# A change to a kernel

A Trainium2 kernel in raw Bass. Each change is traced through the code before it is run; then its result is given, and at the end why.

## The inputs

From the reference program:

~~~python
kernel_name = 'mk_macaron_d1_jaxref_r8_ea59f0'
~~~

The reference program's inputs, by name, type and shape:

~~~text
L0_attn_hidden_states: float32 [8, 256, 256]
L0_attn_in_proj_w: float32 [1408, 256]
L0_attn_conv_w: float32 [512, 1, 4]
L0_attn_conv_b: float32 [512]
L0_attn_dt_proj_w: float32 [512, 128]
L0_attn_dt_proj_b: float32 [512]
L0_attn_A_log: float32 [512, 16]
L0_attn_D_param: float32 [512]
L0_attn_out_proj_w: float32 [256, 512]
L0_attn_ln1_w: float32 [256]
L0_attn_ln2_w: float32 [256]
L0_attn_gate_w: float32 [1024, 256]
L0_attn_up_w: float32 [1024, 256]
L0_attn_down_w: float32 [256, 1024]
L0_ffn_gate_w: float32 [256, 32]
L0_ffn_wg: float32 [32, 256, 96]
L0_ffn_wu: float32 [32, 256, 96]
L0_ffn_wd: float32 [32, 96, 256]
L0_ffn_sg: float32 [256, 192]
L0_ffn_su: float32 [256, 192]
L0_ffn_sd: float32 [192, 256]
~~~

## The kernel

This version passes the check below. Parts that the changes do not touch are left out, as marked.

~~~python
import concourse.bass as bass
from concourse import mybir
from contextlib import ExitStack
P = 128
SEQ, BATCH, DM = 256, 8, 256
KC = DM // P
EXPERTS, FEXP, TOPK, FSH = 32, 96, 6, 192
DI, NST, DXB, RANK, TAPS = 512, 16, 128, 128, 4
JC = DI // P
INTER = 1024
EPS = 1e-5
ROUTED = EXPERTS * FEXP // P
FFN_CHUNKS = ROUTED + -(-FSH // P)
MLP_CHUNKS = INTER // P
PARTS = 3
TT = SEQ // P
PAIRS = NST // 2
UNITS = JC * PAIRS
SCW = EXPERTS + 2
WSLOTS, MSLOTS, HSLOTS, USLOTS = 8, 3, 4, 3
SIDES, GUBS = 3, 3
TRIPLES, CSLOTS = ROUTED // 3, 3
RAWS, WAHEAD = 3, 3
ROUTE = (2, 3, 1, 3, 2, 2, 2, 4)
NORMS_OF = {"f1": ("ln1", "ln2a"), "f2": ("ln2", "ln1b")}
GROWS = {
# ... lines 27 to 60 left out
                "x_done": 1},
    "x": {"side_filled": 1, "x_padded": 1, "conv": 2 * TAPS, "x_tanh": 1, "x_done": 1},
    "split": {"side_filled": 1, "part_hi": 2, "part_rest": 1, "part_mid": 1, "part_lo": 1,
              "stacked": 16 * 4 * PARTS},
    "dt": {"side_filled": 1, "dt_pre": 4, "dt_exp": 1},
    "sp": {"dt_ln": 1, "dt_fix": 2, "decay_zero": 2},
    "sp_dt": {"dt_fix": 2},
    "sp_x": {"dtx": 1},
    "y0": {"y_init": JC},
    "ub": {"b_filled": 1, "decay": 2, "driven": 1},
    **{name: {"c_filled": 1, "scanned": 1, "read_out": 1, "y_sum": sums}
       for name, sums in (("unit_first", 0), ("unit", 1), ("unit_last", 3))},
# ... lines 73 to 75 left out
STARTS = {"x2_free": 16}
def kind_of(item):
# ... lines 78 to 95 left out
    return item[0]
def norm(which):
    return [("n1", which), ("n2", which), ("nm", which)]
def routing(call):
    return [("rt1", call)] + [("rq", call, i) for i in range(len(ROUTE))]
def items_of(t):
    if t < 0:
        return [("load", 0)] + norm("ln1") + routing("f1")
    mamba, mlp = 0 <= t - 1 < BATCH, 0 <= t - 2 < BATCH
    first, twin, second, own = t < BATCH - 1, t == 1, 3 <= t < BATCH, t >= BATCH - 1
    ready = (["f1"] if first else []) + (["f2"] if twin or second else [])
    hand = [("hx", call) for call in ready] + [("rt2", call) for call in ready]
    following = t == 0 or t + 2 < BATCH
    keep = [("keep",)] if second else []
    keep += [("load", 0)] if following else []
    norms = norm("lnA") + norm("rms1") if mamba else []
    project = ([("split", 0), ("x", 0), ("split", 1), ("x", 1), ("z", 0), ("split", 2), ("z", 1),
                ("dt", 0), ("dt", 1), ("sp",), ("sp_dt",), ("sp_x",), ("y0",)] if mamba else [])
    units = [(k, u) for u in range(UNITS) for k in ("ub", "unit")] if mamba else []
    last = [("yz",), ("outp",)] + norm("rms2") if mamba else []
    r0 = [("r0",)] if mamba else []
    r0 += [("again",)] if t < 2 else [("shift",)] if t < BATCH else []
    r0 += [("again_n",)] if 1 <= t < BATCH - 1 else []
    ln2 = norm("ln2") + routing("f2") if mlp and not own else []
    ln1 = norm("ln1") + routing("f1") if following else []
    if t == 0:
        ln1 = ln1[:1] + [("load", 1)] + ln1[1:] + norm("ln1b") + routing("f2")
    ahead = [(k, c) for c in range(MSLOTS) for k in ("mgn", "mdn")] if 0 <= t + 1 - 2 < BATCH else []
    ff = ffn_items(t)
    along = norms + project
    length = LENGTH if twin or first and second else SHORT
    scan = r0 + (merge(units, ln2 + ln1, length) if units else ln2 + ln1) + last
    if not mlp:
        return hand + keep + merge(ff[:-TAIL], along + scan, length) + ahead + ff[-TAIL:]
    if own:
        chain = mlp_items() + ahead + norm("ln2a") + routing("f1") + [("rt2", "f1"), ("hx", "f1")]
        if not mamba:
            return chain + ff
        return hand + keep + merge(chain, along, LENGTH) + merge(ff[:-TAIL], scan, LENGTH) + ff[-TAIL:]
    heavy = mlp_items() + ahead + ff
    return hand + heavy[:6] + keep + merge(heavy[6:-TAIL], along + scan, length) + heavy[-TAIL:]
LENGTH = {"n1": 3, "n2": 3, "nm": 2, "rq": 0.75, "split": 2.25, "x": 10.0, "z": 3,
          "dt": 3, "sp": 3, "sp_dt": 3, "sp_x": 2, "y0": 2,
          "ub": 2, "unit": 2, ("unit", UNITS - 1): 8, "rt1": 2,
          "yz": 3.9, "outp": 3, "g": 1.3, "u": 1.3, "down": 1.7, "gum": 1.7, "cmb": 0.2}
SHORT = {"n1": 3, "n2": 6.0, "nm": 2.0, "rq": 0.75, "split": 2.25, "x": 5, "z": 3,
          "dt": 3, "sp": 3, "sp_dt": 3, "sp_x": 2, "y0": 2,
          "ub": 2, "unit": 2, ("unit", UNITS - 1): 8, "rt1": 2,
          "yz": 3.9, "outp": 3, "g": 1.3, "u": 1.3, "down": 1.7, "gum": 1.7, "cmb": 0.2}
TAIL = 6
DLAG = 3
def merge(heavy, light, length):
    def starts(items):
        at, out = 0.0, []
        for it in items:
            out.append(at)
            at += length.get(it, length.get(it[0], 0.1))
        return [x / at for x in out]
    both = [(x, 0, i, it) for i, (x, it) in enumerate(zip(starts(heavy), heavy))]
    both += [(x, 1, i, it) for i, (x, it) in enumerate(zip(starts(light), light))]
    return [b[3] for b in sorted(both, key=lambda b: b[:3])]
def mlp_items():
    out = []
    for p in range(MLP_CHUNKS + 2):
        if p < MLP_CHUNKS:
            out.append(("gum", "mlp", p))
            if p + MSLOTS < MLP_CHUNKS:
                out.append(("mg", p + MSLOTS))
        if p >= 2:
            out.append(("down", "mlp", p - 2))
            if p - 2 + MSLOTS < MLP_CHUNKS:
                out.append(("md", p - 2 + MSLOTS))
    return out + [("end", "mlp")]
def last_in(slot):
    return slot + (FFN_CHUNKS - 1 - slot) // WSLOTS * WSLOTS
# ... lines 171 to 176 left out
        now, before = p < FFN_CHUNKS, 1 <= p <= FFN_CHUNKS
# ... lines 178 to 198 left out
LAG = {"n1": 0, "n2": 0, "nm": 3, "rq": 0, "split": 0, "x": 0, "z": 1, "dt": 0, "sp": 1, "sp_dt": 0,
       "sp_x": 0, "y0": 0, "ub": 0, "unit": 1, "rt1": 0, "outp": 4,
       "r0": 0, "yz": 0}
LATE = {"centered", "normed", "gated", "hidden", "m_hidden", "weighted", "residual", "x_hi", "x_split", "kept",
        "r_base", "routing", "comb_ready", "z_done", "padded", "conv", "x_done", "part_rest",
        "part_lo", "dt_fix", "dtx", "y_init", "decay_zero", "driven", "scanned", "read_out",
        "y_gated", "mixed", "y_sum", "w_split", "load_paced"} | {
            f"mlp_{w}{i}" for w in ("gu", "down") for i in range(MSLOTS)}
def late_order(items):
    out, held, left = [], None, 0
    for it in items:
        light = it[0] in LAG
        if held is not None and (light or left == 0):
            out.append(held)
            held = None
        if light and LAG[it[0]]:
            held, left = it, LAG[it[0]]
        else:
            out.append(it)
            left -= 1
    return out + ([held] if held is not None else [])
USES = {
    "side": {"n1c": [("centered", 1)], "n2": [("logged", 1)],
             "rt1": [("rt_exp", 1)], "rt2": [("comb_ready", 1)],
             "z": [("z_done", 1)], "x": [("x_padded", 1)],
             "x_first": [("x_padded", 1)], "split": [("part_rest", 1)],
             "dt": [("dt_pre", 4)], "ub": [("scanned", 1)],
             **{name: [("read_out", 1)] for name in ("unit_first", "unit", "unit_last")},
             "cmb": [("comb_copied", 1)],
             "outp": [("mixed", 2)]},
    "gub": {"g": [("gated", 1)], "u": [("u_copied", 1)], "gum": [("m_hidden", 1)]},
}
ENDED_BY = {"g": "by_g", "ub": "unit"}
BANKS = {"side": SIDES, "gub": GUBS}
# ... lines 233 to 235 left out
        self.before, self.base = [], []
# ... lines 237 to 261 left out
def macaron_kernel(nc, d):
    F32, F32R, BF16 = mybir.dt.float32, mybir.dt.float32r, mybir.dt.bfloat16
    ALU, ACT, AX = mybir.AluOpType, mybir.ActivationFunctionType, mybir.AxisListType
    times = [-1, 0, 1, 2, 3] + list(range(BATCH - 2, BATCH + 2))
    steps = [items_of(t) for t in times]
    LOOP = times.index(3)
    TURNS = BATCH - 2 - 3
# ... lines 269 to 271 left out
    with ctx:
        def sb(name, shape, dt=F32):
            return ctx.enter_context(nc.sbuf_tensor(name, shape, dt))
        def bank(name):
            return ctx.enter_context(nc.psum_tensor(name, [P, 512], F32))
        w_halves = nc.dram_tensor("w_halves", [FFN_CHUNKS, P, 2, 2, KC, P], F32, kind="Internal").ap()
# ... lines 278 to 280 left out
        PROJ = 2 * DI + DI + DXB + RANK
# ... lines 282 to 284 left out
        vecs = sb("vecs", [P, JC, 3 + TAPS])
# ... lines 286 to 291 left out
        sel_e = sb("sel_e", [PARTS * EXPERTS, TRIPLES * P], BF16)
# ... lines 293 to 306 left out
        comb = sb("comb", [PARTS * EXPERTS, 2 * SEQ], BF16)
        u_sb = [sb(f"u_sb{i}", [P, 2 * SEQ]) for i in range(USLOTS)]
        weight = [sb(f"weight{i}", [P, 2 * SEQ]) for i in range(CSLOTS)]
# ... lines 310 to 315 left out
        z2 = sb("z2", [P, JC, SEQ])
        xs = sb("xs", [P, JC, SEQ])
        dts = sb("dts", [P, JC, SEQ])
        dtx = sb("dtx", [P, JC, SEQ])
        y = xs
        rn = dts[:, 0:KC, :]
        bst = sb("bst", [PARTS * 32, JC, SEQ], BF16)
        cst = sb("cst", [PARTS * 32, 4, JC, SEQ], BF16)
        ring = sb("ring", [P, 4, 2, SEQ])
        ubuf = ring[:, :, :, :].rearrange("p a b s -> p (a b) s")[:, 0:JC, :]
        lbuf = ring[:, :, :, :].rearrange("p a b s -> p (a b) s")[:, JC:2 * JC, :]
        tmp = ring[:, 2, :, :]
        dtr = ring[:, 3, 1, :]
        ysum = ring[:, 3, :, :]
        xpad = ring[:, :, :, :].rearrange("p a b s -> p (a b s)")[
            :, 0:2 * (SEQ + TAPS - 1)].rearrange("p (h s) -> p h s", h=2)
        decays = sb("decays", [P, 2, 2, SEQ])
        decay = [decays[:, i, :, :] for i in range(2)]
        parts = decays[:, :, :, :].rearrange("p a h s -> p (a h s)").bitcast(BF16)[
            :, 0:PARTS * 2 * SEQ].rearrange("p (a h s) -> p a h s", a=PARTS, h=2)
        sc = sb("sc", [P, TT, SCW])
        rep = sb("rep", [P, TT, SCW])
        top8 = sb("top8", [P, TT, 8])
# ... lines 339 to 344 left out
        gub = [bank(f"gub{i}") for i in range(GUBS)]
        acc = [bank(f"acc{i}") for i in range(KC)]
        side = [bank(f"side{i}") for i in range(SIDES)]
        names = sorted({s for g in GROWS.values() for s in g})
        sem = {s: ctx.enter_context(nc.semaphore(s)) for s in names}
        w_mean = ctx.enter_context(nc.semaphore("w_mean"))
        consts = ctx.enter_context(nc.semaphore("consts"))
        w_small = ctx.enter_context(nc.semaphore("w_small"))
        w_mamba = ctx.enter_context(nc.semaphore("w_mamba"))
        w_ffn = [ctx.enter_context(nc.semaphore(f"w_ffn{i}")) for i in range(4)]
        a_exp = ctx.enter_context(nc.semaphore("a_exp"))
        a_ready = ctx.enter_context(nc.semaphore("a_ready"))
        zeroed = ctx.enter_context(nc.semaphore("zeroed"))
        SLICES = [(0, 2), (2, 8), (8, 16), (16, FFN_CHUNKS)]
        block = ctx.enter_context(nc.Block())
        class Step:
            def __init__(self, eng, n, turn):
                self.eng, self.n, self.turn = eng, n, turn
                self.at = led.before[n]
            def t(self):
                return times[self.n] if self.turn is None else self.turn + times[self.n]
            def value(self, s, v):
                if self.turn is None:
                    return v if v > 0 else None
                assert v > 0, s
                return self.turn * led.per_turn.get(s, 0) + v
            def count(self, s, item, k, back=0):
                return self.value(s, led.base[self.n].get(s, 0) + self.at[item].get(s, 0) + k - back)
            def prior(self, s):
                v = led.base[self.n].get(s, 0)
                return self.value(s, v) if v else None
            def use(self, pool, item, w=0):
                mine = led.uses[pool][self.n]
                return next(i for i, u in enumerate(mine) if u[0] == item and u[1] == w)
            def side_of(self, item, w=0):
                return side[self.use("side", item, w) % SIDES]
            def gub_of(self, item):
                return gub[self.use("gub", item) % GUBS]
            def last_use(self, pool, item, w=0):
                mine, back = led.uses[pool][self.n], BANKS[pool]
                local = self.use(pool, item, w)
                if local >= back:
                    it, _, s, k = mine[local - back]
                    it = (ENDED_BY.get(it[0], it[0]),) + it[1:]
                    return [(s, self.count(s, it, k))]
                ends = {u[2] for u in mine[-back:]} if self.n == LOOP else set()
                n = self.n - 1
                while n > 0 and len(led.uses[pool][n]) < back:
                    n -= 1
                ends |= {u[2] for u in led.uses[pool][n][-back:]} if n >= 0 else set()
                return [(s, self.prior(s)) for s in sorted(ends)]
        def walk(eng, do, late=False):
            for n, items in enumerate(steps):
                items = late_order(items) if late else items
                if n == LOOP:
                    with eng.Fori(0, TURNS) as turn:
                        s = Step(eng, n, turn)
                        for it in items:
                            do(s, it)
                else:
                    s = Step(eng, n, None)
                    for it in items:
                        do(s, it)
        def pair(b):
            return b[:, :].rearrange("p (h s) -> p h s", h=2)
        def twice(ap):
            return ap.unsqueeze(1).broadcast_to([P, 2, SEQ])
        @block.sync
        def _(sp):
            sp.dma_start(mean_w[:], d["mean_w"]).then_inc(w_mean, 16)
            def ffn_slice(i):
                lo, hi = SLICES[i]
                sp.dma_start(w_down[:, lo:hi, :], d["w_down"][:, lo:hi, :]).then_inc(w_ffn[i], 16)
            def do(s, it):
# ... lines 419 to 454 left out
                    sp.dma_start(wr[i][:].bitcast(F32), w_halves[c]).then_inc(sem[f"w_back{i}"], 16)
                if it[0] == "split":
                    sp.wait_ge(sem["part_lo"], s.count("part_lo", it, 1))
                    for q in range(4):
                        for a in range(PARTS):
                            rows = slice(32 * a, 32 * a + 32)
                            src = parts[32 * q:32 * q + 32, a, :, :]
                            if it[1] == 0:
                                dst, src = bst[rows, q, :], src[:, 0, :]
                            else:
                                j = 2 * (it[1] - 1)
                                dst = cst[rows, q, j:j + 2, :]
                            sp.dma_start(dst, src).then_inc(sem["stacked"], 16)
                if it[0] == "again":
                    if ("r0",) in s.at:
                        sp.wait_ge(sem["r_base"], s.count("r_base", ("r0",), 1))
# ... lines 471 to 487 left out
        def _(pe):
# ... lines 489 to 491 left out
            def glu_half(s, it, half):
                c = it[2]
                a, b = spans[s.n]
                out = s.gub_of(it)[:, a:b]
                w = wr[c % WSLOTS]
                for k in range(KC):
                    mm(out, w[:, 0, half, k, :], x_hi[:, k, a:b], start=(k == 0), stop=False)
                    mm(out, w[:, 0, half, k, :], x_lo[:, k, a:b], start=False, stop=False)
                    last = mm(out, w[:, 1, half, k, :], x_hi[:, k, a:b], start=False,
                              stop=(k == KC - 1))
                return last
            def do(s, it):
# ... lines 504 to 541 left out
                elif kind == "cmb":
# ... lines 543 to 545 left out
                        for call in ("f1", "f2"):
                            if ("rt2", call) in s.at:
                                pe.wait_ge(sem["comb_ready"], s.count("comb_ready", ("rt2", call), 1))
                    for over, least in s.last_use("side", it):
                        pe.wait_ge(sem[over], least)
                    mm(s.side_of(it)[:, a:b], sel_e[:, c * P:(c + 1) * P], comb[:, a:b],
                       start=True, stop=True).then_inc(sem["comb_filled"], 1)
                elif kind == "down":
                    _, call, c = it
# ... lines 555 to 563 left out
                        pe.wait_ge(sem["m_hidden"], s.count("m_hidden", ("gum", call, c), 1))
# ... lines 565 to 648 left out
                elif kind == "dt":
# ... lines 650 to 653 left out
                    for h in range(2):
                        j = 2 * it[1] + h
                        last = mm(b[:, h * SEQ:(h + 1) * SEQ], w_dt[:, j * P:(j + 1) * P], dtr,
                                  start=True, stop=True)
                    last.then_inc(sem["side_filled"], 1)
                elif kind in ("ub", "unit"):
                    u = it[1]
                    j, p = u // PAIRS, u % PAIRS
                    if kind == "ub" and u == 0:
                        pe.wait_ge(sem["stacked"], s.count("stacked", ("split", 2), 16 * 4 * PARTS))
                    for over, least in s.last_use("side", it):
                        pe.wait_ge(sem[over], least)
                    b = s.side_of(it)
                    for h in range(2):
# ... lines 668 to 671 left out
                        else:
                            last = mm(b[:, h * SEQ:(h + 1) * SEQ], sel_c[:, (n % 4) * P:(n % 4 + 1) * P],
                                      cst[:, n // 4, j, :], start=True, stop=True)
                    last.then_inc(sem["b_filled" if kind == "ub" else "c_filled"], 1)
                elif kind == "outp":
                    pe.wait_ge(sem["y_gated"], s.count("y_gated", ("yz",), 1))
                    for over, least in s.last_use("side", it):
                        pe.wait_ge(sem[over], least)
                    b = s.side_of(it)
                    for k in range(KC):
# ... lines 682 to 687 left out
        def _(act):
            A = nc.scalar.activation
# ... lines 690 to 692 left out
            def do(s, it):
# ... lines 694 to 702 left out
                elif kind == "cmb":
# ... lines 704 to 708 left out
                        act.wait_ge(sem["weighted"], s.count("weighted", of, 1))
                    elif (least := s.prior("weighted")) is not None:
                        act.wait_ge(sem["weighted"], least)
                    A(weight[c % CSLOTS][:, a:b], s.side_of(it)[:, a:b], ACT.Copy).then_inc(
                        sem["comb_copied"], 1)
                elif kind == "u":
                    c = it[2]
# ... lines 716 to 721 left out
                    A(u_sb[c % USLOTS][:, a:b], s.gub_of(it)[:, a:b], ACT.Copy).then_inc(sem["u_copied"], 1)
# ... lines 723 to 756 left out
                            act.wait_ge(sem["y_gated"], least)
# ... lines 758 to 762 left out
                        act.wait_ge(sem["y_sum"], least)
                    if (least := s.count("conv", it, 0)) is not None:
                        act.wait_ge(sem["conv"], least)
                    A(xpad[:, :, TAPS - 1:], pair(s.side_of(it)), ACT.Copy).then_inc(sem["x_padded"], 1)
                    act.wait_ge(sem["conv"], s.count("conv", it, 2 * TAPS))
                    act.wait_ge(sem["part_lo"], s.count("part_lo", ("split", it[1]), 1))
                    if (least := s.count("x_done", it, 0)) is not None:
                        act.wait_ge(sem["x_done"], least)
                    A(tmp[:], xs[:, 2 * it[1]:2 * it[1] + 2, :], ACT.Tanh).then_inc(sem["x_tanh"], 1)
                elif kind == "split":
                    act.wait_ge(sem["side_filled"], s.count("side_filled", it, 1))
                    if it[1] == 0 and (least := s.prior("scanned")) is not None:
                        act.wait_ge(sem["scanned"], least)
                    if it[1] == 0 and (least := s.prior("y_sum")) is not None:
                        act.wait_ge(sem["y_sum"], least)
                    if (least := s.count("stacked", it, 0)) is not None:
                        act.wait_ge(sem["stacked"], least)
                    b = pair(s.side_of(it))
                    if it[1] == 0:
                        A(dtr, b[:, 1, :], ACT.Copy).then_inc(sem["part_hi"], 1)
                        A(parts[:, 0, 0, :], b[:, 0, :], ACT.Copy).then_inc(sem["part_hi"], 1)
                        act.wait_ge(sem["part_rest"], s.count("part_rest", it, 1))
                        A(parts[:, 1, 0, :], tmp[:, 0, :], ACT.Copy).then_inc(sem["part_mid"], 1)
                    else:
                        for h in range(2):
                            A(parts[:, 0, h, :], b[:, h, :], ACT.Copy).then_inc(sem["part_hi"], 1)
                        act.wait_ge(sem["part_rest"], s.count("part_rest", it, 1))
                        A(parts[:, 1, :, :], tmp[:], ACT.Copy).then_inc(sem["part_mid"], 1)
                elif kind == "dt":
                    act.wait_ge(sem["side_filled"], s.count("side_filled", it, 1))
                    if it[1] == 0:
                        act.wait_ge(sem["conv"], s.count("conv", ("x", 1), 2 * TAPS))
                        if (least := s.prior("y_sum")) is not None:
                            act.wait_ge(sem["y_sum"], least)
                        if (least := s.prior("decay")) is not None:
                            act.wait_ge(sem["decay"], least)
                    b = pair(s.side_of(it))
                    for h in range(2):
                        j = 2 * it[1] + h
                        A(ubuf[:, j, :], b[:, h, :], ACT.Abs, bias=vecs[:, j, 1:2]).then_inc(sem["dt_pre"], 1)
                        A(dts[:, j, :], b[:, h, :], ACT.Relu, bias=vecs[:, j, 1:2]).then_inc(sem["dt_pre"], 1)
                    act.wait_ge(sem["dt_pre"], s.count("dt_pre", it, 4))
                    u = ubuf[:, 2 * it[1]:2 * it[1] + 2, :]
                    A(u, u, ACT.Exp, scale=-1.0).then_inc(sem["dt_exp"], 1)
                elif kind == "sp":
                    act.wait_ge(sem["dt_exp"], s.count("dt_exp", ("dt", 1), 1))
                    act.wait_ge(sem["x_done"], s.count("x_done", ("x", 1), 1))
                    act.wait_ge(sem["part_lo"], s.count("part_lo", ("split", 2), 1))
                    A(lbuf, ubuf, ACT.Ln, bias=1.0).then_inc(sem["dt_ln"], 1)
                elif kind == "ub":
                    u = it[1]
                    j, p = u // PAIRS, u % PAIRS
                    if u == 0:
                        act.wait_ge(sem["dt_fix"], s.count("dt_fix", ("sp_dt",), 2))
                        if s.n == 2:
                            act.wait_ge(a_ready, 1)
                    if u < 2:
                        act.wait_ge(sem["stacked"], s.count("stacked", ("split", 2), 16 * 4 * PARTS))
                        act.wait_ge(sem["decay_zero"], s.count("decay_zero", ("sp",), 2))
                    if (least := s.count("scanned", it, 1, back=2)) is not None:
                        act.wait_ge(sem["scanned"], least)
                    for h in range(2):
                        n = 2 * p + h
                        A(decay[u % 2][:, h, 1:SEQ], dts[:, j, 1:SEQ], ACT.Exp,
                          scale=a_neg[:, j, n:n + 1]).then_inc(sem["decay"], 1)
            walk(act, do)
        @block.vector
        def _(dve):
            v = nc.vector
            v.memset(x2kept[:], 0.0).then_inc(sem["x2_free"], STARTS["x2_free"])
            v.memset(eps_col[:], EPS).then_inc(zeroed, 1)
            v.memset(marks[:, :, 0:1], -1.0).then_inc(zeroed, 1)
            v.memset(marks[:, :, 1:2], -2.0).then_inc(zeroed, 1)
            dve.wait_ge(zeroed, 3)
            dve.wait_ge(a_exp, 1)
            v.tensor_scalar(a_neg[:], a_neg[:], -1.0, None, ALU.mult).then_inc(a_ready, 1)
            v.tensor_copy(sc[:, :, EXPERTS:SCW], marks[:]).then_inc(a_ready, 1)
            v.tensor_scalar(vecs[:, :, 2:], vecs[:, :, 2:], 0.5, None, ALU.mult).then_inc(a_ready, 1)
            dve.wait_ge(a_ready, 3)
            def do(s, it):
                kind = it[0]
# ... lines 844 to 846 left out
                    v.scalar_tensor_tensor(h, h, 1.0, b[:, 0:SEQ], ALU.add, ALU.mult).then_inc(sem["gated"], 1)
                    dve.wait_ge(sem["gated"], s.count("gated", it, 1))
                    v.tensor_tensor(h, h, b[:, SEQ:2 * SEQ], ALU.mult).then_inc(sem["m_hidden"], 1)
# ... lines 850 to 856 left out
                                           ALU.mult).then_inc(sem["gated"], 1)
# ... lines 858 to 911 left out
                            dve.wait_ge(sem["decay"], least)
# ... lines 913 to 935 left out
                            dve.wait_ge(sem["y_sum"], least)
# ... lines 937 to 941 left out
                            dve.wait_ge(sem["y_init"], least)
# ... lines 943 to 949 left out
                                                ALU.add).then_inc(sem["conv"], 1)
                            else:
                                dve.wait_ge(sem["conv"], s.count("conv", it, 2 * k + h - 1))
                                v.scalar_tensor_tensor(o, i, w, o, ALU.mult,
                                                       ALU.add).then_inc(sem["conv"], 1)
                    dve.wait_ge(sem["x_tanh"], s.count("x_tanh", it, 1))
                    o = xs[:, 2 * it[1]:2 * it[1] + 2, :]
                    v.scalar_tensor_tensor(o, tmp[:], 1.0, o, ALU.add, ALU.mult).then_inc(sem["x_done"], 1)
                elif kind == "split":
                    if it[1] == 0 and (least := s.prior("y_sum")) is not None:
                        dve.wait_ge(sem["y_sum"], least)
# ... lines 961 to 964 left out
                        dve.wait_ge(sem["x_done"], least)
                    v.tensor_tensor(tmp[:, 0:n, :], b[:, 0:n, :], parts[:, 0, 0:n, :],
                                    ALU.subtract).then_inc(sem["part_rest"], 1)
                    dve.wait_ge(sem["part_mid"], s.count("part_mid", it, 1))
                    v.tensor_tensor(parts[:, 2, 0:n, :], tmp[:, 0:n, :], parts[:, 1, 0:n, :],
                                    ALU.subtract).then_inc(sem["part_lo"], 1)
                elif kind == "sp":
                    dve.wait_ge(sem["stacked"], s.count("stacked", ("split", 2), 16 * 4 * PARTS))
                    for i in range(2):
                        v.memset(decay[i][:, :, 0:1], 0.0).then_inc(sem["decay_zero"], 1)
                    dve.wait_ge(sem["dt_exp"], s.count("dt_exp", ("dt", 1), 1))
                    if (least := s.prior("driven")) is not None:
                        dve.wait_ge(sem["driven"], least)
                    v.tensor_scalar(dtx[:], ubuf, 1.0, -1.0, ALU.add, ALU.add).then_inc(sem["dt_fix"], 1)
                    dve.wait_ge(sem["dt_fix"], s.count("dt_fix", it, 1))
                    v.tensor_tensor(dtx[:], ubuf, dtx[:], ALU.subtract).then_inc(sem["dt_fix"], 1)
                elif kind == "sp_dt":
                    dve.wait_ge(sem["dt_fix"], s.count("dt_fix", ("sp",), 2))
                    dve.wait_ge(sem["dt_ln"], s.count("dt_ln", ("sp",), 1))
                    v.tensor_tensor(dtx[:], dtx[:], lbuf, ALU.add).then_inc(sem["dt_fix"], 1)
                    dve.wait_ge(sem["dt_fix"], s.count("dt_fix", it, 1))
                    v.tensor_tensor(dts[:], dtx[:], dts[:], ALU.add).then_inc(sem["dt_fix"], 1)
                elif kind == "sp_x":
                    dve.wait_ge(sem["dt_fix"], s.count("dt_fix", ("sp_dt",), 2))
                    dve.wait_ge(sem["x_done"], s.count("x_done", ("x", 1), 1))
                    v.tensor_tensor(dtx[:], dts[:], xs[:], ALU.mult).then_inc(sem["dtx"], 1)
                elif kind == "y0":
                    dve.wait_ge(sem["dtx"], s.count("dtx", ("sp_x",), 1))
                    for j in range(JC):
                        v.tensor_scalar(y[:, j, :], xs[:, j, :], vecs[:, j, 0:1], None,
                                        ALU.mult).then_inc(sem["y_init"], 1)
                elif kind == "ub":
                    u = it[1]
                    j = u // PAIRS
                    if u == 0:
                        dve.wait_ge(sem["dtx"], s.count("dtx", ("sp_x",), 1))
                    dve.wait_ge(sem["b_filled"], s.count("b_filled", it, 1))
                    b = pair(s.side_of(it))
                    v.tensor_tensor(b, twice(dtx[:, j, :]), b, ALU.mult).then_inc(sem["driven"], 1)
                elif kind == "unit":
                    u = it[1]
                    w = ring[:, u % 3, :, :]
                    dve.wait_ge(sem["decay"], s.count("decay", ("ub", u), 2))
                    dve.wait_ge(sem["driven"], s.count("driven", ("ub", u), 1))
                    if u >= 3:
                        by = u - 3 if (u - 3) % PAIRS else u - 2
                        dve.wait_ge(sem["y_sum"], s.count("y_sum", ("unit", by), 1))
                    v.tensor_tensor_scan(w.rearrange("p h s -> p (h s)"),
                                         decay[u % 2][:, :, :].rearrange("p h s -> p (h s)"),
                                         s.side_of(("ub", u))[:, :],
                                         0.0, ALU.mult, ALU.add).then_inc(sem["scanned"], 1)
                    dve.wait_ge(sem["c_filled"], s.count("c_filled", it, 1))
                    dve.wait_ge(sem["scanned"], s.count("scanned", it, 1))
                    v.tensor_tensor(w, w, pair(s.side_of(it)), ALU.mult).then_inc(sem["read_out"], 1)
                elif kind == "yz":
                    dve.wait_ge(sem["y_sum"], s.count("y_sum", ("unit", UNITS - 1), 3))
                    dve.wait_ge(sem["z_done"], s.count("z_done", ("z", 1), 1))
                    v.tensor_tensor(y[:], y[:], z2[:], ALU.mult).then_inc(sem["y_gated"], 1)
                elif kind == "outp":
                    dve.wait_ge(sem["side_filled"], s.count("side_filled", it, 1))
                    dve.wait_ge(sem["r_base"], s.count("r_base", ("r0",), 1))
# ... lines 1026 to 1028 left out
            def route(s, it):
                E = EXPERTS
                out, piece = c3[it[1]], it[2]
                done = [0]
                def link(ins):
                    done[0] += 1
                    ins.then_inc(sem["routing"], 1)
                def settle():
                    dve.wait_ge(sem["routing"], s.count("routing", it, done[0]))
# ... lines 1038 to 1076 left out
        def _(pool):
            def do(s, it):
# ... lines 1079 to 1099 left out
                    pool.wait_ge(sem["u_copied"], s.count("u_copied", ("u", "ff", c), 1))
                    pool.wait_ge(sem["gated"], s.count("gated", ("by_g", "ff", c), 1))
# ... lines 1102 to 1107 left out
                    pool.wait_ge(sem["comb_copied"], s.count("comb_copied", ("cmb", "ff", c // 3), 1))
                    nc.gpsimd.tensor_tensor(h, h, weight[c // 3 % CSLOTS][:, a:b],
                                            ALU.mult).then_inc(sem["weighted"], 1)
                if it[0] == "unit" and it[1] % PAIRS:
# ... lines 1112 to 1114 left out
                    pool.wait_ge(sem["read_out"], s.count("read_out", it, 1))
                    if p == 1:
                        if j:
                            pool.wait_ge(sem["y_sum"], s.count("y_sum", it, 0))
                        add(ysum, ring[:, (u - 1) % 3], ring[:, u % 3], ALU.add).then_inc(sem["y_sum"], 1)
                    else:
                        pool.wait_ge(sem["y_sum"], s.count("y_sum", it, 0))
                        add(ysum, ysum, ring[:, u % 3], ALU.add).then_inc(sem["y_sum"], 1)
                    if p == PAIRS - 1:
                        pool.wait_ge(sem["y_sum"], s.count("y_sum", it, 1))
                        add(ysum[:, 0], ysum[:, 0], ysum[:, 1], ALU.add).then_inc(sem["y_sum"], 1)
                        if j == 0:
                            pool.wait_ge(sem["y_init"], s.count("y_init", ("y0",), JC))
                        pool.wait_ge(sem["y_sum"], s.count("y_sum", it, 2))
                        add(y[:, j], y[:, j], ysum[:, 0], ALU.add).then_inc(sem["y_sum"], 1)
            walk(pool, do, late=True)
def kernel(**inputs):
# ... lines 1132 to 1138 left out
    def feat(a):
        return c(a.reshape(a.shape[0] // P, P, a.shape[1]).transpose(1, 0, 2))
# ... lines 1141 to 1143 left out
    def by_quarter(a):
        return a.reshape(TRIPLES, 4, 3, 32, -1).transpose(0, 2, 1, 3, 4).reshape(EXPERTS * FEXP, -1)
    def columns(experts, shared):
        w = np.concatenate([by_quarter(experts.transpose(0, 2, 1)).T, shared,
                            np.zeros((DM, pad), np.float32)], axis=1)
        return w.reshape(KC, P, FFN_CHUNKS, P).transpose(2, 1, 0, 3)
    w_gu = np.stack([columns(g["ffn_wg"], g["ffn_sg"]), columns(g["ffn_wu"], g["ffn_su"])], axis=2)
    down = feat(np.concatenate([by_quarter(g["ffn_wd"]), g["ffn_sd"],
                                np.zeros((pad, DM), np.float32)]))
    def hidden_chunks(w):
        return w.reshape(MLP_CHUNKS, P, KC, P).transpose(0, 3, 2, 1)
# ... lines 1155 to 1168 left out
    vecs = np.concatenate([g["attn_D_param"][:, None], g["attn_dt_proj_b"][:, None],
                           g["attn_conv_b"][:, None], g["attn_conv_w"][:, 0, :]], axis=1)
# ... lines 1171 to 1175 left out
    sel_e = (k96 == f // 32).astype(bf)
# ... lines 1177 to 1189 left out
    d = {k: nc.dram_tensor(f"in_{k}", v.shape, _m.dt.from_np(v.dtype), kind="ExternalInput").ap()
         for k, v in arrays.items()}
    d["out"] = nc.dram_tensor("out", xt.shape, _m.dt.float32, kind="ExternalOutput").ap()
# ... lines 1193 to 1197 left out
~~~

## The check

Each version is built for the chip and then run in the instruction-level simulator with its race detector on. The run must end, and the outputs must be finite and agree with the reference within bounds. A version can fail by a data race, a semaphore race, a deadlock, NaN or inf, wrong values, a read of memory that it has not written, or a refusal by the build. The simulator fills memory that was never written with NaN and refuses most reads of bytes that still belong to an earlier tile.

## Change 1, to the kernel above

~~~diff
--- before.py
+++ after.py
@@ -61,12 +61,12 @@
                 "x_done": 1},
     "x": {"side_filled": 1, "x_padded": 1, "conv": 2 * TAPS, "x_tanh": 1, "x_done": 1},
     "split": {"side_filled": 1, "part_hi": 2, "part_rest": 1, "part_mid": 1, "part_lo": 1,
-              "stacked": 16 * 4 * PARTS},
+              "spread": 16, "stacked": 16 * PARTS},
     "dt": {"side_filled": 1, "dt_pre": 4, "dt_exp": 1},
-    "sp": {"dt_ln": 1, "dt_fix": 2, "decay_zero": 2},
+    "sp": {"dt_ln": 1, "dt_fix": 2},
     "sp_dt": {"dt_fix": 2},
     "sp_x": {"dtx": 1},
-    "y0": {"y_init": JC},
+    "y0": {"y_init": 1},
     "ub": {"b_filled": 1, "decay": 2, "driven": 1},
     **{name: {"c_filled": 1, "scanned": 1, "read_out": 1, "y_sum": sums}
        for name, sums in (("unit_first", 0), ("unit", 1), ("unit_last", 3))},
@@ -98,6 +98,15 @@
     return [("n1", which), ("n2", which), ("nm", which)]
 def routing(call):
     return [("rt1", call)] + [("rq", call, i) for i in range(len(ROUTE))]
+def unit_items():
+    out = []
+    for u in range(UNITS):
+        j, p = u // PAIRS, u % PAIRS
+        out += [("ub", u), ("unit", u)]
+        out += [("yz", j - 1)] if p == 2 and j else []
+        out += [("sp_dt", j + 1), ("sp_x", j + 1)] if p == 3 and j + 1 < JC else []
+        out += [("y0", j)] if p == 4 else []
+    return out
 def items_of(t):
     if t < 0:
         return [("load", 0)] + norm("ln1") + routing("f1")
@@ -109,10 +118,10 @@
     keep = [("keep",)] if second else []
     keep += [("load", 0)] if following else []
     norms = norm("lnA") + norm("rms1") if mamba else []
-    project = ([("split", 0), ("x", 0), ("split", 1), ("x", 1), ("z", 0), ("split", 2), ("z", 1),
-                ("dt", 0), ("dt", 1), ("sp",), ("sp_dt",), ("sp_x",), ("y0",)] if mamba else [])
-    units = [(k, u) for u in range(UNITS) for k in ("ub", "unit")] if mamba else []
-    last = [("yz",), ("outp",)] + norm("rms2") if mamba else []
+    project = ([("split", 0), ("x", 0), ("dt", 0), ("split", 1), ("dt", 1), ("x", 1), ("sp",), ("split", 2),
+                ("z", 0), ("sp_dt", 0), ("sp_x", 0), ("z", 1)] if mamba else [])
+    units = unit_items() if mamba else []
+    last = [("yz", JC - 1), ("outp",)] + norm("rms2") if mamba else []
     r0 = [("r0",)] if mamba else []
     r0 += [("again",)] if t < 2 else [("shift",)] if t < BATCH else []
     r0 += [("again_n",)] if 1 <= t < BATCH - 1 else []
@@ -135,13 +144,13 @@
     heavy = mlp_items() + ahead + ff
     return hand + heavy[:6] + keep + merge(heavy[6:-TAIL], along + scan, length) + heavy[-TAIL:]
 LENGTH = {"n1": 3, "n2": 3, "nm": 2, "rq": 0.75, "split": 2.25, "x": 10.0, "z": 3,
-          "dt": 3, "sp": 3, "sp_dt": 3, "sp_x": 2, "y0": 2,
-          "ub": 2, "unit": 2, ("unit", UNITS - 1): 8, "rt1": 2,
-          "yz": 3.9, "outp": 3, "g": 1.3, "u": 1.3, "down": 1.7, "gum": 1.7, "cmb": 0.2}
+          "dt": 3, "sp": 4, "sp_dt": 0.6, "sp_x": 0.3, "y0": 0.3,
+          "ub": 2, "unit": 2, ("unit", UNITS - 1): 8, "rt1": 2, "yz": 0.4,
+          ("yz", JC - 1): 3, "outp": 3, "g": 1.3, "u": 1.3, "down": 1.7, "gum": 1.7, "cmb": 0.2}
 SHORT = {"n1": 3, "n2": 6.0, "nm": 2.0, "rq": 0.75, "split": 2.25, "x": 5, "z": 3,
-          "dt": 3, "sp": 3, "sp_dt": 3, "sp_x": 2, "y0": 2,
-          "ub": 2, "unit": 2, ("unit", UNITS - 1): 8, "rt1": 2,
-          "yz": 3.9, "outp": 3, "g": 1.3, "u": 1.3, "down": 1.7, "gum": 1.7, "cmb": 0.2}
+          "dt": 3, "sp": 4, "sp_dt": 0.6, "sp_x": 0.3, "y0": 0.3,
+          "ub": 2, "unit": 2, ("unit", UNITS - 1): 8, "rt1": 2, "yz": 0.4,
+          ("yz", JC - 1): 3, "outp": 3, "g": 1.3, "u": 1.3, "down": 1.7, "gum": 1.7, "cmb": 0.2}
 TAIL = 6
 DLAG = 3
 def merge(heavy, light, length):
@@ -201,7 +210,7 @@
        "r0": 0, "yz": 0}
 LATE = {"centered", "normed", "gated", "hidden", "m_hidden", "weighted", "residual", "x_hi", "x_split", "kept",
         "r_base", "routing", "comb_ready", "z_done", "padded", "conv", "x_done", "part_rest",
-        "part_lo", "dt_fix", "dtx", "y_init", "decay_zero", "driven", "scanned", "read_out",
+        "part_lo", "dt_fix", "dtx", "y_init", "driven", "scanned", "read_out",
         "y_gated", "mixed", "y_sum", "w_split", "load_paced"} | {
             f"mlp_{w}{i}" for w in ("gu", "down") for i in range(MSLOTS)}
 def late_order(items):
@@ -224,9 +233,9 @@
              "x_first": [("x_padded", 1)], "split": [("part_rest", 1)],
              "dt": [("dt_pre", 4)], "ub": [("scanned", 1)],
              **{name: [("read_out", 1)] for name in ("unit_first", "unit", "unit_last")},
-             "cmb": [("comb_copied", 1)],
              "outp": [("mixed", 2)]},
-    "gub": {"g": [("gated", 1)], "u": [("u_copied", 1)], "gum": [("m_hidden", 1)]},
+    "gub": {"g": [("gated", 1)], "u": [("u_copied", 1)], "gum": [("m_hidden", 1)],
+            "cmb": [("comb_copied", 1)]},
 }
 ENDED_BY = {"g": "by_g", "ub": "unit"}
 BANKS = {"side": SIDES, "gub": GUBS}
@@ -322,8 +331,8 @@
         bst = sb("bst", [PARTS * 32, JC, SEQ], BF16)
         cst = sb("cst", [PARTS * 32, 4, JC, SEQ], BF16)
         ring = sb("ring", [P, 4, 2, SEQ])
-        ubuf = ring[:, :, :, :].rearrange("p a b s -> p (a b) s")[:, 0:JC, :]
-        lbuf = ring[:, :, :, :].rearrange("p a b s -> p (a b) s")[:, JC:2 * JC, :]
+        ubuf = sb("ubuf", [P, JC, SEQ])
+        lbuf = sb("lbuf", [P, JC, SEQ])
         tmp = ring[:, 2, :, :]
         dtr = ring[:, 3, 1, :]
         ysum = ring[:, 3, :, :]
@@ -331,8 +340,8 @@
             :, 0:2 * (SEQ + TAPS - 1)].rearrange("p (h s) -> p h s", h=2)
         decays = sb("decays", [P, 2, 2, SEQ])
         decay = [decays[:, i, :, :] for i in range(2)]
-        parts = decays[:, :, :, :].rearrange("p a h s -> p (a h s)").bitcast(BF16)[
-            :, 0:PARTS * 2 * SEQ].rearrange("p (a h s) -> p a h s", a=PARTS, h=2)
+        parts = sb("parts", [P, PARTS, 2, SEQ], BF16)
+        rows = nc.dram_tensor("rows", [3, P, PARTS, 2, SEQ], BF16, kind="Internal").ap()
         sc = sb("sc", [P, TT, SCW])
         rep = sb("rep", [P, TT, SCW])
         top8 = sb("top8", [P, TT, 8])
@@ -455,16 +464,18 @@
                     sp.dma_start(wr[i][:].bitcast(F32), w_halves[c]).then_inc(sem[f"w_back{i}"], 16)
                 if it[0] == "split":
                     sp.wait_ge(sem["part_lo"], s.count("part_lo", it, 1))
-                    for q in range(4):
-                        for a in range(PARTS):
-                            rows = slice(32 * a, 32 * a + 32)
-                            src = parts[32 * q:32 * q + 32, a, :, :]
-                            if it[1] == 0:
-                                dst, src = bst[rows, q, :], src[:, 0, :]
-                            else:
-                                j = 2 * (it[1] - 1)
-                                dst = cst[rows, q, j:j + 2, :]
-                            sp.dma_start(dst, src).then_inc(sem["stacked"], 16)
+                    i = it[1]
+                    hs = slice(0, 2 if i else 1)
+                    sp.dma_start(rows[i][:, :, hs, :], parts[:, :, hs, :]).then_inc(sem["spread"], 16)
+                    sp.wait_ge(sem["spread"], s.count("spread", it, 16))
+                    for a in range(PARTS):
+                        src = rows[i].rearrange("(q r) a h s -> a r q h s", q=4)[a]
+                        to = slice(32 * a, 32 * a + 32)
+                        if i == 0:
+                            dst, src = bst[to, :, :], src[:, :, 0, :]
+                        else:
+                            dst = cst[to, :, 2 * (i - 1):2 * i, :]
+                        sp.dma_start(dst, src).then_inc(sem["stacked"], 16)
                 if it[0] == "again":
                     if ("r0",) in s.at:
                         sp.wait_ge(sem["r_base"], s.count("r_base", ("r0",), 1))
@@ -546,9 +557,9 @@
                         for call in ("f1", "f2"):
                             if ("rt2", call) in s.at:
                                 pe.wait_ge(sem["comb_ready"], s.count("comb_ready", ("rt2", call), 1))
-                    for over, least in s.last_use("side", it):
+                    for over, least in s.last_use("gub", it):
                         pe.wait_ge(sem[over], least)
-                    mm(s.side_of(it)[:, a:b], sel_e[:, c * P:(c + 1) * P], comb[:, a:b],
+                    mm(s.gub_of(it)[:, a:b], sel_e[:, c * P:(c + 1) * P], comb[:, a:b],
                        start=True, stop=True).then_inc(sem["comb_filled"], 1)
                 elif kind == "down":
                     _, call, c = it
@@ -660,7 +671,7 @@
                     u = it[1]
                     j, p = u // PAIRS, u % PAIRS
                     if kind == "ub" and u == 0:
-                        pe.wait_ge(sem["stacked"], s.count("stacked", ("split", 2), 16 * 4 * PARTS))
+                        pe.wait_ge(sem["stacked"], s.count("stacked", ("split", 2), 16 * PARTS))
                     for over, least in s.last_use("side", it):
                         pe.wait_ge(sem[over], least)
                     b = s.side_of(it)
@@ -674,7 +685,7 @@
                                       cst[:, n // 4, j, :], start=True, stop=True)
                     last.then_inc(sem["b_filled" if kind == "ub" else "c_filled"], 1)
                 elif kind == "outp":
-                    pe.wait_ge(sem["y_gated"], s.count("y_gated", ("yz",), 1))
+                    pe.wait_ge(sem["y_gated"], s.count("y_gated", ("yz", JC - 1), 1))
                     for over, least in s.last_use("side", it):
                         pe.wait_ge(sem[over], least)
                     b = s.side_of(it)
@@ -709,7 +720,7 @@
                         act.wait_ge(sem["weighted"], s.count("weighted", of, 1))
                     elif (least := s.prior("weighted")) is not None:
                         act.wait_ge(sem["weighted"], least)
-                    A(weight[c % CSLOTS][:, a:b], s.side_of(it)[:, a:b], ACT.Copy).then_inc(
+                    A(weight[c % CSLOTS][:, a:b], s.gub_of(it)[:, a:b], ACT.Copy).then_inc(
                         sem["comb_copied"], 1)
                 elif kind == "u":
                     c = it[2]
@@ -775,8 +786,8 @@
                         act.wait_ge(sem["scanned"], least)
                     if it[1] == 0 and (least := s.prior("y_sum")) is not None:
                         act.wait_ge(sem["y_sum"], least)
-                    if (least := s.count("stacked", it, 0)) is not None:
-                        act.wait_ge(sem["stacked"], least)
+                    if (least := s.count("spread", it, 0)) is not None:
+                        act.wait_ge(sem["spread"], least)
                     b = pair(s.side_of(it))
                     if it[1] == 0:
                         A(dtr, b[:, 1, :], ACT.Copy).then_inc(sem["part_hi"], 1)
@@ -791,7 +802,6 @@
                 elif kind == "dt":
                     act.wait_ge(sem["side_filled"], s.count("side_filled", it, 1))
                     if it[1] == 0:
-                        act.wait_ge(sem["conv"], s.count("conv", ("x", 1), 2 * TAPS))
                         if (least := s.prior("y_sum")) is not None:
                             act.wait_ge(sem["y_sum"], least)
                         if (least := s.prior("decay")) is not None:
@@ -806,19 +816,14 @@
                     A(u, u, ACT.Exp, scale=-1.0).then_inc(sem["dt_exp"], 1)
                 elif kind == "sp":
                     act.wait_ge(sem["dt_exp"], s.count("dt_exp", ("dt", 1), 1))
-                    act.wait_ge(sem["x_done"], s.count("x_done", ("x", 1), 1))
-                    act.wait_ge(sem["part_lo"], s.count("part_lo", ("split", 2), 1))
-                    A(lbuf, ubuf, ACT.Ln, bias=1.0).then_inc(sem["dt_ln"], 1)
+                    A(lbuf[:], ubuf[:], ACT.Ln, bias=1.0).then_inc(sem["dt_ln"], 1)
                 elif kind == "ub":
                     u = it[1]
                     j, p = u // PAIRS, u % PAIRS
-                    if u == 0:
-                        act.wait_ge(sem["dt_fix"], s.count("dt_fix", ("sp_dt",), 2))
-                        if s.n == 2:
-                            act.wait_ge(a_ready, 1)
-                    if u < 2:
-                        act.wait_ge(sem["stacked"], s.count("stacked", ("split", 2), 16 * 4 * PARTS))
-                        act.wait_ge(sem["decay_zero"], s.count("decay_zero", ("sp",), 2))
+                    if p == 0:
+                        act.wait_ge(sem["dt_fix"], s.count("dt_fix", ("sp_dt", j), 2))
+                    if u == 0 and s.n == 2:
+                        act.wait_ge(a_ready, 1)
                     if (least := s.count("scanned", it, 1, back=2)) is not None:
                         act.wait_ge(sem["scanned"], least)
                     for h in range(2):
@@ -833,7 +838,9 @@
             v.memset(eps_col[:], EPS).then_inc(zeroed, 1)
             v.memset(marks[:, :, 0:1], -1.0).then_inc(zeroed, 1)
             v.memset(marks[:, :, 1:2], -2.0).then_inc(zeroed, 1)
-            dve.wait_ge(zeroed, 3)
+            for i in range(2):
+                v.memset(decay[i][:, :, 0:1], 0.0).then_inc(zeroed, 1)
+            dve.wait_ge(zeroed, 5)
             dve.wait_ge(a_exp, 1)
             v.tensor_scalar(a_neg[:], a_neg[:], -1.0, None, ALU.mult).then_inc(a_ready, 1)
             v.tensor_copy(sc[:, :, EXPERTS:SCW], marks[:]).then_inc(a_ready, 1)
@@ -969,35 +976,34 @@
                     v.tensor_tensor(parts[:, 2, 0:n, :], tmp[:, 0:n, :], parts[:, 1, 0:n, :],
                                     ALU.subtract).then_inc(sem["part_lo"], 1)
                 elif kind == "sp":
-                    dve.wait_ge(sem["stacked"], s.count("stacked", ("split", 2), 16 * 4 * PARTS))
-                    for i in range(2):
-                        v.memset(decay[i][:, :, 0:1], 0.0).then_inc(sem["decay_zero"], 1)
                     dve.wait_ge(sem["dt_exp"], s.count("dt_exp", ("dt", 1), 1))
                     if (least := s.prior("driven")) is not None:
                         dve.wait_ge(sem["driven"], least)
-                    v.tensor_scalar(dtx[:], ubuf, 1.0, -1.0, ALU.add, ALU.add).then_inc(sem["dt_fix"], 1)
+                    v.tensor_scalar(dtx[:], ubuf[:], 1.0, -1.0, ALU.add, ALU.add).then_inc(sem["dt_fix"], 1)
                     dve.wait_ge(sem["dt_fix"], s.count("dt_fix", it, 1))
-                    v.tensor_tensor(dtx[:], ubuf, dtx[:], ALU.subtract).then_inc(sem["dt_fix"], 1)
+                    v.tensor_tensor(dtx[:], ubuf[:], dtx[:], ALU.subtract).then_inc(sem["dt_fix"], 1)
                 elif kind == "sp_dt":
+                    j = it[1]
                     dve.wait_ge(sem["dt_fix"], s.count("dt_fix", ("sp",), 2))
                     dve.wait_ge(sem["dt_ln"], s.count("dt_ln", ("sp",), 1))
-                    v.tensor_tensor(dtx[:], dtx[:], lbuf, ALU.add).then_inc(sem["dt_fix"], 1)
+                    v.tensor_tensor(dtx[:, j], dtx[:, j], lbuf[:, j], ALU.add).then_inc(sem["dt_fix"], 1)
                     dve.wait_ge(sem["dt_fix"], s.count("dt_fix", it, 1))
-                    v.tensor_tensor(dts[:], dtx[:], dts[:], ALU.add).then_inc(sem["dt_fix"], 1)
+                    v.tensor_tensor(dts[:, j], dtx[:, j], dts[:, j], ALU.add).then_inc(sem["dt_fix"], 1)
                 elif kind == "sp_x":
-                    dve.wait_ge(sem["dt_fix"], s.count("dt_fix", ("sp_dt",), 2))
+                    j = it[1]
+                    dve.wait_ge(sem["dt_fix"], s.count("dt_fix", ("sp_dt", j), 2))
                     dve.wait_ge(sem["x_done"], s.count("x_done", ("x", 1), 1))
-                    v.tensor_tensor(dtx[:], dts[:], xs[:], ALU.mult).then_inc(sem["dtx"], 1)
+                    v.tensor_tensor(dtx[:, j], dts[:, j], xs[:, j], ALU.mult).then_inc(sem["dtx"], 1)
                 elif kind == "y0":
-                    dve.wait_ge(sem["dtx"], s.count("dtx", ("sp_x",), 1))
-                    for j in range(JC):
-                        v.tensor_scalar(y[:, j, :], xs[:, j, :], vecs[:, j, 0:1], None,
-                                        ALU.mult).then_inc(sem["y_init"], 1)
+                    j = it[1]
+                    dve.wait_ge(sem["dtx"], s.count("dtx", ("sp_x", j), 1))
+                    v.tensor_scalar(y[:, j, :], xs[:, j, :], vecs[:, j, 0:1], None,
+                                    ALU.mult).then_inc(sem["y_init"], 1)
                 elif kind == "ub":
                     u = it[1]
                     j = u // PAIRS
-                    if u == 0:
-                        dve.wait_ge(sem["dtx"], s.count("dtx", ("sp_x",), 1))
+                    if u % PAIRS == 0:
+                        dve.wait_ge(sem["dtx"], s.count("dtx", ("sp_x", j), 1))
                     dve.wait_ge(sem["b_filled"], s.count("b_filled", it, 1))
                     b = pair(s.side_of(it))
                     v.tensor_tensor(b, twice(dtx[:, j, :]), b, ALU.mult).then_inc(sem["driven"], 1)
@@ -1017,9 +1023,10 @@
                     dve.wait_ge(sem["scanned"], s.count("scanned", it, 1))
                     v.tensor_tensor(w, w, pair(s.side_of(it)), ALU.mult).then_inc(sem["read_out"], 1)
                 elif kind == "yz":
-                    dve.wait_ge(sem["y_sum"], s.count("y_sum", ("unit", UNITS - 1), 3))
+                    j = it[1]
+                    dve.wait_ge(sem["y_sum"], s.count("y_sum", ("unit", PAIRS * j + PAIRS - 1), 3))
                     dve.wait_ge(sem["z_done"], s.count("z_done", ("z", 1), 1))
-                    v.tensor_tensor(y[:], y[:], z2[:], ALU.mult).then_inc(sem["y_gated"], 1)
+                    v.tensor_tensor(y[:, j], y[:, j], z2[:, j], ALU.mult).then_inc(sem["y_gated"], 1)
                 elif kind == "outp":
                     dve.wait_ge(sem["side_filled"], s.count("side_filled", it, 1))
                     dve.wait_ge(sem["r_base"], s.count("r_base", ("r0",), 1))
@@ -1123,8 +1130,7 @@
                     if p == PAIRS - 1:
                         pool.wait_ge(sem["y_sum"], s.count("y_sum", it, 1))
                         add(ysum[:, 0], ysum[:, 0], ysum[:, 1], ALU.add).then_inc(sem["y_sum"], 1)
-                        if j == 0:
-                            pool.wait_ge(sem["y_init"], s.count("y_init", ("y0",), JC))
+                        pool.wait_ge(sem["y_init"], s.count("y_init", ("y0", j), 1))
                         pool.wait_ge(sem["y_sum"], s.count("y_sum", it, 2))
                         add(y[:, j], y[:, j], ysum[:, 0], ALU.add).then_inc(sem["y_sum"], 1)
             walk(pool, do, late=True)
~~~

### Trace

1. Hunks in order.
- `GROWS`: `split` gets `spread` 16 and `stacked` 16·3 = 48; `decay_zero` goes; `y0` becomes 1 per item.
- `unit_items`: `yz`, `sp_dt`, `sp_x`, `y0` become per-j and are placed among the units.
- `project`: `dt` 0 and 1 move ahead of `x` 1, `split` 2 and both `z`.
- `LENGTH`, `SHORT`, `LATE`: weights and one name.
- `USES`: `cmb` moves from the `side` banks to the `gub` banks.
- `ubuf`, `lbuf`, `parts` get their own SBUF; `rows` is a new DRAM tensor.
- SP `split`: one DMA to DRAM, a wait, then three DMAs back.
- PE and ACT: `cmb` on `gub_of`; `stacked` wait 48; `outp` waits on the last `yz`.
- ACT: `split` waits `spread`; `dt` loses the `conv` wait; `sp` loses `x_done` and `part_lo`; `ub` waits `sp_dt` j.
- DVE: the decay zero column is set once at the start; `sp_dt`, `sp_x`, `y0`, `yz` work per j. Pool waits `y_init` for each j.

2. `spread` and `rows`. SP waits `part_lo`, issues the store, and waits `s.count("spread", it, 16)` before the three reads. Only one `spread` DMA is in flight, since each is waited before the next. The Trainium skill's DMA page states that a dependent DMA needs the first one's full completion count, and that wait supplies it. Shapes: `rows[i]` is [128,3,2,256]; "(q r) a h s -> a r q h s" with q=4 and index a gives [32,4,2,256]; `cst[to, :, 2*(i-1):2*i, :]` is [32,4,2,256]. For i=0, [32,4,256] meets `bst[to, :, :]`. They match.

3. `stacked`. Three items of 48 make 144 per step, and PE waits on the value after `split` 2, the full total, so mixed completions cannot satisfy it early. Can the next step overwrite `bst`, `cst` or `rows` too soon? ACT's `split` 0 waits `s.prior("y_sum")`, which follows every `read_out`, hence every B and C matmul, and those follow the `stacked` wait. Closed by that line.

4. `parts`. ACT rewrites it in `split` i+1 after `s.count("spread", it, 0)`, so the store that reads it has landed. It no longer overlies `decays`, so dropping the `stacked` waits in ACT `ub` and DVE `sp` loses nothing.

5. Decay zero column. `v.memset(decay[i][:, :, 0:1], 0.0)` twice with `wait_ge(zeroed, 5)`: increments are eps 1, marks 2, decay 2, so 5. ACT writes only `1:SEQ`, and no printed line writes column 0 afterwards.

6. `cmb` on `gub`. PE waits `last_use("gub", it)`; ACT copies from `gub_of(it)` and raises `comb_copied`, the release named in `USES`. Both sides pick the bank by the same use index mod 3. `g`, `u` and `gum` keep their releases. The order comes from `ffn_items`, partly left out; no printed line makes a cycle.

7. Per-j chain, j=0. Project runs `sp`, then `sp_dt` 0, `sp_x` 0. Units: ub0, unit0, ..., unit3, then `sp_dt` 1, `sp_x` 1, then ub4, unit4, `y0` 0. `y` is `xs`; `y0` j writes `xs[:, j]` after `sp_x` j has read it, by the `dtx` wait. Pool's add for j comes at unit 8j+7 after `y_init` j. A middle trip: `yz` 0 after unit 10 waits `y_sum` of unit 7 with 3, which Pool reaches from `read_out` of unit 7, already issued. The last: `yz` 3 follows unit 31, and `outp` waits for it. ACT `ub` 8 waits `sp_dt` 1, issued after unit 3. No cycle.

8. `lbuf` and `ubuf` reuse. The last reader of `lbuf` is `sp_dt` 3; ACT itself waits `dt_fix` of ("sp_dt", 3) at ub 24, before the next step's `Ln`. The `ubuf` readers in `sp` precede that count too. Both are ordered.

9. `ring`. `xpad` covers the first 518 floats (slot 0 and 6 floats of slot 1), `tmp` slot 2, `dtr` half of slot 3. With `ubuf` out of the ring, `dt` 0 no longer meets `xpad`, so the `conv` wait is not needed for that. Unit 0 writes slot 0 only after `b_filled`, hence after `stacked` of `split` 2; `x` 1 is earlier on DVE and its `x_done` is waited by `sp_x`.

10. Early `dt` and `dts`. ACT's `dt` 0 runs `A(dts[:, j, :], b[:, h, :], ACT.Relu, ...)` for j = 0 and 1. The unchanged line `rn = dts[:, 0:KC, :]` with KC = 2 names exactly those bytes. Who still needs `rn` then? Before the change, PE had issued `split` 0–2, `x` 0–1 and `z` 0–1 ahead of `dt` 0, so ACT's wait on `side_filled` for `dt` 0 came after every projection matmul; the `conv` wait for `x` 1 added to it. In the new order `split` 1, `x` 1, `split` 2 and both `z` are issued after `dt` 0.

11. What `rn` holds. Its writers and readers are in left-out lines. Its shape [P, 2, 256] is that of one batch's normalized activations, which `rms1` makes just before the projections, and `x_hi`/`x_lo` are occupied by the FFN merged alongside. Of the items, `r0` and the units come after `dt` in the old order, so `rn` must be dead by old `dt` 0; its possible life is the norms and the projections. If the projections take `rn` as an operand, ACT's Relu write into `dts[:, 0:2]` has no order against PE's reads for `split` 1 onward: the only waits in `dt` are `side_filled` of `dt` 0, prior `y_sum` and prior `decay`, none of which cover later PE matmuls. The Trainium skill's architecture page says engines run in parallel unless a semaphore stands between them.

12. Space. `ubuf` 4096 B, `lbuf` 4096 B, `parts` 3072 B: 11264 B per partition more. The total cannot be formed, as most allocations are left out, so it is not judged.

13. Weighing. Synchronization of `spread`, `stacked`, the per-j chain and the `gub` move all close on printed waits. The open danger is the `dts`/`rn` overlap: moving `dt` ahead of the remaining projections removes the only order that protected `rn`, and nothing printed replaces it. The reader of `rn` is unseen, so this is likely and not certain. The forecast is a data race between ACT's `dt` 0 writes and PE's later projection reads, flagged before any value is compared.

Verdict before the run: it fails with a data race (chance of passing: 40 in 100).

### Result

The version failed with a data race.

~~~text
RaceCondition: Single-core race (core 0)
WRITE(dts) without proper synchronization with prior op READ(dts) which is PE instruction #481, but this WRITE is only synchronized with PE instructions through #476.
Prior Instruction I-1492 :  PE Matmult out=[dt.float32@side2_set+256:[[512, 128], [1, 256]]] in=[dt.float32@dts_set:[[1024, 128], [1, 256]], dt.float32@w_in_set+1408:[[3584, 128], [1, 128]]] start_tensor_calc=True stop_tensor_calc=False tile_size=(128, 128) tile_position=(0, 0) 
Current Instruction I-7803 : ACT Activation out=[dt.float32@dts_set:[[1024, 128], [1, 256]]] in=[dt.float32@side1_set:[[512, 128], [1, 256]], dt.float32@vecs_set+1:[[28, 128], [1, 1]], 1, 0] func=ActivationFunctionType.Relu  update:S[dt_pre]++1
~~~

## Trying a fix

Steps 10 and 11 found it: ACT #I-7803, the Relu of `dt` 0 into `dts`, is ordered only through PE #476, while PE #481 still reads those bytes as `rn`, likely for `split` 1. A repair must keep `rn` alive through `z` 1; separate storage preserves the early `dt`.

~~~diff
--- before.py
+++ after.py
@@ -328,5 +328,5 @@
         dtx = sb("dtx", [P, JC, SEQ])
         y = xs
-        rn = dts[:, 0:KC, :]
+        rn = sb("rn", [P, KC, SEQ])[:, :, :]
         bst = sb("bst", [PARTS * 32, JC, SEQ], BF16)
         cst = sb("cst", [PARTS * 32, 4, JC, SEQ], BF16)
~~~

With separate bytes, no write of `dts` can reach an operand of the projections. The next batch's `rn`, likely written by DVE, follows the old PE reads through DVE's `side_filled` wait in `outp`. The remaining risks are 2048 more bytes per partition, whose total cannot be formed, and a left-out line that relied on the overlap or a second race further on. The changed chain otherwise closes on printed waits, so a pass is more likely than not. Chance of passing: 77 in 100.

The patched version passed the check.

The run confirms that separate bytes for `rn` end the race and that the allocation fits the build; the patched version was not run on a chip. The patch cures the fault, adds no wait and keeps the early `dt`, for 2048 bytes more per partition. That `z` 1 reads `rn` and DVE writes it are guesses at left-out lines. Moving `dt` behind `z` 1 would take back part of the change.

## Why change 1 failed

The waits before a write must cover, directly or through other waits, the last reader on another engine through every alias. `rn = dts[:, 0:KC, :]` had no guard of its own against the writes of `dt` 0: in the old `project` list `dt` 0 came after every `split`, `x` and `z`, so its `side_filled` wait covered their matmuls. A chip could meet the race too: by the Trainium skill's architecture page unsynchronized access to one memory is a real hazard, and Relu values could enter later projections. Not run.

The trace in hindsight. The forecast was right; steps 10 and 11 decided it. That the projections read `rn` was an inference from shape and item order, since those lines are left out; the message settles it for the matmul that it names. Step 11's "the only waits in `dt`" omits the wait on `dt_pre`; that wait stands after the Relu writes of `dt` 0 and counts ACT's own instructions, so the finding holds.

Step 3 is true but leaves out a link: "ACT's `split` 0 waits `s.prior("y_sum")`, which follows every `read_out`" guards ACT's write, and reaches `bst` only through `part_lo` and SP's wait on it.

Step 12 formed no space total; the patched version, larger still by `rn`, shows that it fits. Step 6 rested on `ffn_items`; the pass settles it in the simulator.

To carry over. When an item is moved earlier in a static order, list every alias of the buffers it writes and check that its waits, directly or through other waits, still cover the earlier accesses through each alias; here a `side_filled` count protected `rn` only by the item's late place.
